# Image normalisation rewritten to work from the partial batch statistics with a per-image variance path, and the k_stack initialisation split into per-slice memsets

A Trainium2 kernel in raw Bass, reviewed for correctness before it was run.

## The reference

~~~python
import numpy as np
import jax
import jax.numpy as jnp
def _softmax(x, axis=-1):
    return jax.nn.softmax(x, axis=axis)
def _gelu(x):
    return jax.nn.gelu(x, approximate=True)
def _silu(x):
    return jax.nn.silu(x)
def _sigmoid(x):
    return jax.nn.sigmoid(x)
def _layernorm(x, axis=-1, eps=1e-05):
    m = jnp.mean(x, axis=axis, keepdims=True)
    v = jnp.var(x, axis=axis, keepdims=True)
    return (x - m) / jnp.sqrt(v + eps)
def _scatter_add(tgt, idx, src, axis=0):
    return tgt.at[idx].add(src)
def _segment_sum(src, seg, n):
    return jax.ops.segment_sum(src, seg, n)
kernel_name = 'mk_conv_attn_hybrid_d2_conv_nchw512_r4_e19f9f'
def setup_inputs(seed: int=0):
    np.random.seed(seed)
    _w = jnp.asarray
    def _rec_inputs():
        import jax
        import jax.numpy as jnp
        _gk = jax.random.key(seed)
        x = 7.22e-05 + 1 * jax.random.normal(jax.random.fold_in(_gk, 1), (16, 128, 16, 16), jnp.float32)
        return x
    x = _rec_inputs()
    def _L0_conv_setup():
        import jax, jax.numpy as jnp
        import numpy as np
        DN = ('NCHW', 'OIHW', 'NCHW')
        def conv3x3(x, w):
            return jax.lax.conv_general_dilated(x, w, (1, 1), [(1, 1), (1, 1)], dimension_numbers=DN)
        key = jax.random.key(seed)
        ks = jax.random.split(key, 5)
        N, C, H, W = (16, 128, 16, 16)
        fan = C * 3 * 3
        s = 1.0 / np.sqrt(fan)
        x = jax.random.normal(ks[0], (N, C, H, W), dtype=jnp.float32)
        Wq = jax.random.normal(ks[1], (C, C, 3, 3), dtype=jnp.float32) * s
        Wk = jax.random.normal(ks[2], (C, C, 3, 3), dtype=jnp.float32) * s
        Wv = jax.random.normal(ks[3], (C, C, 3, 3), dtype=jnp.float32) * s
        Wc = jax.random.normal(ks[4], (C, C, 3, 3), dtype=jnp.float32) * s
        gamma = jnp.ones((C,), dtype=jnp.float32)
        beta = jnp.zeros((C,), dtype=jnp.float32)
        return {'x': x, 'Wq': Wq, 'Wk': Wk, 'Wv': Wv, 'Wc': Wc, 'gamma': gamma, 'beta': beta}
    _L0_conv_all = _L0_conv_setup()
    _L0_conv_in = {k: v for k, v in _L0_conv_all.items() if k in ('Wq', 'Wk', 'Wv', 'Wc', 'gamma', 'beta')}
    del _L0_conv_all
    def _L1_attn_setup():
        import jax, jax.numpy as jnp
        import numpy as np
        S, R, DH = (8, 2, 16)
        key = jax.random.key(seed)
        ks = jax.random.split(key, 7)
        b, n, dim = (2, 512, 128)
        def w(k, i, o):
            return jax.random.normal(k, (i, o), dtype=jnp.float32) / np.sqrt(i)
        return {'x': jax.random.normal(ks[0], (b, n, dim), dtype=jnp.float32), 'wq_s': w(ks[1], dim, S * DH), 'wk_s': w(ks[2], dim, S * DH), 'wv_r': w(ks[3], dim, R * DH), 'wq_r': w(ks[4], dim, S * DH), 'wk_ret': w(ks[5], DH, DH), 'w_out': w(ks[6], S * DH, dim)}
    _L1_attn_all = _L1_attn_setup()
    _L1_attn_in = {k: v for k, v in _L1_attn_all.items() if k in ('wq_s', 'wk_s', 'wv_r', 'wq_r', 'wk_ret', 'w_out')}
    del _L1_attn_all
    def _L1_ffn_setup():
        import jax, jax.numpy as jnp
        import numpy as np
        D_MODEL = 128
        D_FF = 512
        NUM_EXPERTS = 8
        TOP_K = 2
        key = jax.random.key(seed)
        k_x, k_g, k_w1, k_w2 = jax.random.split(key, 4)
        x = jax.random.normal(k_x, (8, 1024, D_MODEL), dtype=jnp.float32)
        Wg = jax.random.normal(k_g, (D_MODEL, NUM_EXPERTS), dtype=jnp.float32) * (1.0 / np.sqrt(D_MODEL))
        W1 = jax.random.normal(k_w1, (NUM_EXPERTS, D_MODEL, D_FF), dtype=jnp.float32) * (1.0 / np.sqrt(D_MODEL))
        W2 = jax.random.normal(k_w2, (NUM_EXPERTS, D_FF, D_MODEL), dtype=jnp.float32) * (1.0 / np.sqrt(D_FF))
        return {'x': x, 'Wg': Wg, 'W1': W1, 'W2': W2}
    _L1_ffn_all = _L1_ffn_setup()
    _L1_ffn_in = {k: v for k, v in _L1_ffn_all.items() if k in ('Wg', 'W1', 'W2')}
    del _L1_ffn_all
    return {'x': x, 'L0_conv_Wq': _L0_conv_in['Wq'], 'L0_conv_Wk': _L0_conv_in['Wk'], 'L0_conv_Wv': _L0_conv_in['Wv'], 'L0_conv_Wc': _L0_conv_in['Wc'], 'L0_conv_gamma': _L0_conv_in['gamma'], 'L0_conv_beta': _L0_conv_in['beta'], 'L1_attn_wq_s': _L1_attn_in['wq_s'], 'L1_attn_wk_s': _L1_attn_in['wk_s'], 'L1_attn_wv_r': _L1_attn_in['wv_r'], 'L1_attn_wq_r': _L1_attn_in['wq_r'], 'L1_attn_wk_ret': _L1_attn_in['wk_ret'], 'L1_attn_w_out': _L1_attn_in['w_out'], 'L1_ffn_Wg': _L1_ffn_in['Wg'], 'L1_ffn_W1': _L1_ffn_in['W1'], 'L1_ffn_W2': _L1_ffn_in['W2']}
def reference(x, L0_conv_Wq, L0_conv_Wk, L0_conv_Wv, L0_conv_Wc, L0_conv_gamma, L0_conv_beta, L1_attn_wq_s, L1_attn_wk_s, L1_attn_wv_r, L1_attn_wq_r, L1_attn_wk_ret, L1_attn_w_out, L1_ffn_Wg, L1_ffn_W1, L1_ffn_W2):
    import jax
    import jax.numpy as jnp
    def _L0_conv_ref(x, Wq, Wk, Wv, Wc, gamma, beta):
        import jax, jax.numpy as jnp
        import numpy as np
        DN = ('NCHW', 'OIHW', 'NCHW')
        def conv3x3(x, w):
            return jax.lax.conv_general_dilated(x, w, (1, 1), [(1, 1), (1, 1)], dimension_numbers=DN)
        C = x.shape[1]
        q = conv3x3(x, Wq)
        k = conv3x3(x, Wk)
        v = conv3x3(x, Wv)
        att = jnp.einsum('nchw,mchw->nmhw', q, k) / jnp.sqrt(jnp.float32(C))
        att = jax.nn.softmax(att, axis=1)
        virt = jnp.einsum('nmhw,mchw->nchw', att, v)
        mu = jnp.mean(virt, axis=(1, 2, 3), keepdims=True)
        var = jnp.var(virt, axis=(1, 2, 3), keepdims=True)
        virt = (virt - mu) * jax.lax.rsqrt(var + 1e-05)
        virt = virt * gamma[None, :, None, None] + beta[None, :, None, None]
        virt = jax.nn.relu(virt)
        virt = conv3x3(virt, Wc)
        return x + virt
    def _L1_attn_ref(x, wq_s, wk_s, wv_r, wq_r, wk_ret, w_out):
        import jax, jax.numpy as jnp
        import numpy as np
        S, R, DH = (8, 2, 16)
        b, n, dim = x.shape
        scale = DH ** (-0.5)
        sq = (x @ wq_s).reshape(b, n, S, DH).transpose(0, 2, 1, 3) * scale
        sk = (x @ wk_s).reshape(b, n, S, DH).transpose(0, 2, 1, 3)
        rv = (x @ wv_r).reshape(b, n, R, DH).transpose(0, 2, 1, 3)
        search_sim = jnp.einsum('bsid,bsjd->bsij', sq, sk)
        search_attn = jax.nn.softmax(search_sim, axis=-1)
        retrieved = jnp.einsum('bsij,brjd->bsird', search_attn, rv)
        rq = (x @ wq_r).reshape(b, n, S, DH).transpose(0, 2, 1, 3) * scale
        rk = retrieved @ wk_ret
        retrieval_sim = jnp.einsum('bsid,bsird->bsir', rq, rk)
        retrieval_attn = jax.nn.softmax(retrieval_sim, axis=-1)
        out = jnp.einsum('bsir,bsird->bsid', retrieval_attn, retrieved)
        out = out.transpose(0, 2, 1, 3).reshape(b, n, S * DH)
        return out @ w_out
    def _L1_ffn_ref(x, Wg, W1, W2):
        import jax, jax.numpy as jnp
        import numpy as np
        D_MODEL = 128
        D_FF = 512
        NUM_EXPERTS = 8
        TOP_K = 2
        B, S, D = x.shape
        E = Wg.shape[-1]
        router_logits = jnp.einsum('bsd,de->bse', x, Wg)
        top_logits, top_idx = jax.lax.top_k(router_logits, TOP_K)
        top_w = jax.nn.softmax(top_logits, axis=-1)
        combine = jnp.sum(jax.nn.one_hot(top_idx, E, dtype=x.dtype) * top_w[..., None], axis=-2)
        xt = x.reshape(B * S, D)
        cw = combine.reshape(B * S, E)
        out = jnp.zeros_like(xt)
        for e in range(E):
            h = jax.nn.silu(xt @ W1[e]) @ W2[e]
            out = out + cw[:, e:e + 1] * h
        return out.reshape(B, S, D)
    def _gn(v, G=32, eps=1e-05):
        B_, C_, H_, W_ = v.shape
        g = v.reshape(B_, G, C_ // G, H_, W_)
        m = jnp.mean(g, axis=(2, 3, 4), keepdims=True)
        s = jnp.var(g, axis=(2, 3, 4), keepdims=True)
        return ((g - m) / jnp.sqrt(s + eps)).reshape(v.shape)
    def _ln_c(v, eps=1e-06):
        m = jnp.mean(v, axis=1, keepdims=True)
        s = jnp.var(v, axis=1, keepdims=True)
        return (v - m) / jnp.sqrt(s + eps)
    def _ln_t(v, eps=1e-05):
        m = jnp.mean(v, axis=-1, keepdims=True)
        s = jnp.var(v, axis=-1, keepdims=True)
        return (v - m) / jnp.sqrt(s + eps)
    def _to_tokens(v):
        B_, C_, H_, W_ = v.shape
        return v.reshape(B_, C_, H_ * W_).transpose(0, 2, 1)
    def _from_tokens(t, like):
        B_, C_, H_, W_ = like.shape
        return t.transpose(0, 2, 1).reshape(B_, C_, H_, W_)
    x = _L0_conv_ref(x, L0_conv_Wq, L0_conv_Wk, L0_conv_Wv, L0_conv_Wc, L0_conv_gamma, L0_conv_beta)
    t = _to_tokens(x)
    t = t + _L1_attn_ref(_ln_t(t), L1_attn_wq_s, L1_attn_wk_s, L1_attn_wv_r, L1_attn_wq_r, L1_attn_wk_ret, L1_attn_w_out)
    t = t + _L1_ffn_ref(_ln_t(t), L1_ffn_Wg, L1_ffn_W1, L1_ffn_W2)
    x = _from_tokens(t, x)
    return x
_drawn_inputs = setup_inputs
def setup_inputs(seed=0):
    import zlib
    import numpy as np
    out = dict(_drawn_inputs(seed))
    spreads = {'L0_conv_gamma': (1.0, 0.2), 'L0_conv_beta': (0.0, 0.1)}
    factors = {}
    for name, (base, spread) in spreads.items():
        noise = np.random.default_rng([zlib.crc32(name.encode()), seed]).standard_normal(out[name].shape)
        drawn = base * np.exp(spread * noise) if base else spread * noise
        out[name] = jnp.asarray(drawn.astype(out[name].dtype))
    for name, factor in factors.items():
        out[name] = (out[name] * factor).astype(out[name].dtype)
    return out
~~~

## The kernel before

This version passed the check below.

Parts that the change does not touch are left out, as marked.

~~~python
from contextlib import ExitStack
import concourse.bass as bass
from concourse import mybir
F32 = mybir.dt.float32
F32R = mybir.dt.float32r
I32 = mybir.dt.int32
BF16 = mybir.dt.bfloat16
ALU = mybir.AluOpType
ACT = mybir.ActivationFunctionType
AX = mybir.AxisListType
P = 128
NI, HW = 16, 16
PIX = HW * HW
TOK = NI * PIX
PAD = HW + 2
CH = 512
NCH = TOK // CH
G = CH // P
TAPS = [(dy, dx) for dy in range(3) for dx in range(3)]
NEG = -1.0e30
EPS = 1e-5
NE = 8
CAP = TOK
TILES = (2 * TOK + NE * (CH - 1)) // CH
SPARE = TILES - 2 * TOK // CH
ROW = P + 4
W_AT, ID_AT = P, P + 1
BLANKED_EARLY = 5
# ... lines 29 to 42 left out
def conv_attention(nc, sb, sem, bank, pad_h, pad_l, resid, virt, ident, wc_h, wc_l, x_chwn, x_cnhw, w_qkv, w_c, stats, ones,
                   power, ret_blocks, late_loads, d_wkretT, consts, f_w1, f_w2, w_split, x_slots, resid_loaded, blank,
                   blanked):
    NS = NCH // 2
    ROWC = PAD * NI
    KX = 3 * P
    ORDER = (1, 2, 0, 3)
    scale = float(P) ** -0.5
    with ExitStack() as ctx:
# ... lines 52 to 173 left out
        def _(pool):
            for edge in (0, HW + 1):
                pool.memset(x_raw[:, edge], 0.0).then_inc(edge_zeroed, 1)
            for half in (v_h, v_l):
                columns = half[:, :, :, :, :].rearrange("p s t u (w n) -> p (s t u) w n", n=NI)
                pool.memset(f32(columns[:, :, 0:PAD:PAD - 1, :]), 0.0).then_inc(edge_zeroed, 1)
            pool.memset(ident[:, :], 0.0).then_inc(ident_zeroed, 1)
            pool.memset(ret_blocks[:, :], 0.0).then_inc(blocks_zeroed, 1)
            pool.memset(power[:, :], -0.5)
# ... lines 183 to 328 left out
        def _(dve):
# ... lines 330 to 340 left out
            def middle(n):
                dve.wait_ge(w_loaded[n + 1], 16)
                need(dve, u_ready, 3 + 2 * (n - 1) if n else 0)
                nc.vector.tensor_tensor(g_sum, taps(n, 0), taps(n, 2), ALU.add).then_inc(u_steps, 1)
                dve.wait_ge(u_steps, 3 * n + 1)
                nc.vector.tensor_tensor(u_mid[:, 0], g_sum, taps(n, 1), ALU.add).then_inc(u_steps, 1)
                nc.vector.tensor_tensor(u_mid[:, 1], g_sum, taps(n, 1), ALU.subtract).then_inc(u_steps, 1)
            def outer_low(n):
                dve.wait_ge(u_high, 3 + 2 * (n - 1) + 1)
# ... lines 350 to 355 left out
            def mixed_halves(sc, j):
# ... lines 357 to 359 left out
                need(dve, y_ready, done)
                nc.vector.scalar_tensor_tensor(y_even, ps_m[2][:, :], 0.5, m_one, ALU.mult, ALU.add).then_inc(halves, 1)
                nc.vector.scalar_tensor_tensor(y_odd, ps_m[2][:, :], -0.5, m_one, ALU.mult, ALU.add).then_inc(halves, 1)
            def even_rows(sc, j):
                at = 2 * (3 * sc + j)
# ... lines 365 to 367 left out
                nc.vector.tensor_tensor(qkv[:, :, j, 0:CH // 2], y_even.rearrange("p (u f) -> p u f", u=2),
                                        ps_m[0][:, :].rearrange("p (u f) -> p u f", u=2), ALU.add).then_inc(y_ready, 1)
            def odd_rows(sc, j):
                at = 2 * (3 * sc + j)
# ... lines 372 to 380 left out
            def shift(c):
# ... lines 382 to 386 left out
                dve.wait_ge(masked, c + 1)
                nc.vector.tensor_reduce(row_max[:, :], scores[:, :, :], AX.X, ALU.max).then_inc(maxed, 1)
                dve.wait_ge(maxed, c + 1)
                nc.vector.tensor_tensor(scores[:, :, :], scores[:, :, :],
                                        row_max[:, :].unsqueeze(2).broadcast_to([P, G, P]), ALU.subtract
                                        ).then_inc(shifted, 1)
            def divide(c):
                dve.wait_ge(a_exp, c + 1)
                nc.vector.tensor_reduce(row_sum[:, :], expd[:, :, :], AX.X, ALU.add).then_inc(summed, 1)
                dve.wait_ge(summed, c + 1)
                nc.vector.reciprocal(row_inv[:, :], row_sum[:, :]).then_inc(inverted, 1)
# ... lines 398 to 402 left out
            def store_virt(c):
                dve.wait_ge(a_out, c + 1)
                nc.vector.tensor_copy(virt[:, :, 2 * c:2 * c + 2, :],
                                      ps_o[:, :].rearrange("p (h w n) -> p n h w", h=2, w=HW)).then_inc(virt_ready, 1)
            def image_stats(sc):
                dve.wait_ge(virt_ready, 2 * sc + 2)
                for n in range(NI):
                    nc.vector.bn_stats(stats[:, n, sc], virt[:, n, 4 * sc:4 * sc + 4].rearrange("p h w -> p (h w)"))
            dve.wait_ge(u_high, 1)
            nc.vector.tensor_tensor(u_l[:, 0, 0], taps(0, 0), f32(u_h[:, 0, 0]), ALU.subtract).then_inc(u_ready, 1)
            mix(0)
            mix(1)
# ... lines 415 to 421 left out
            dve.wait_ge(u_high, 3)
            nc.vector.tensor_tensor(u_l[:, 0, 3], taps(0, 2), f32(u_h[:, 0, 3]), ALU.subtract).then_inc(u_ready, 1)
            mix_low(0, 3)
            middle(1)
# ... lines 426 to 469 left out
        def _(pe):
            U_NEEDED = {(0, 0): 1, (0, 1): 2, (0, 2): 2, (0, 3): 3, (1, 0): 5, (1, 1): 5, (1, 2): 5, (1, 3): 5,
# ... lines 472 to 490 left out
            def score(c):
                pe.wait_ge(y_ready, 6 * (c // 2) + 4)
                need(pe, masked, c)
                for g in range(G):
                    part = slice(g * P, (g + 1) * P)
                    last = pe.matmul(ps_s[:, part], qkv[:, c % 2, 0, part], qkv[:, c % 2, 1, part], start=True, stop=True)
                last.then_inc(a_scores, 1)
            def turn_v(c):
                pe.wait_ge(y_ready, 6 * (c // 2) + 6)
                need(pe, v_tok_ready, c)
                for g in range(G):
                    last = pe.transpose(ps_vt[:, g * P:(g + 1) * P], qkv[:, c % 2, 2, g * P:(g + 1) * P], ident[:, :])
                last.then_inc(v_turned, 1)
            def turn(c):
                pe.wait_ge(probs_ready, c + 1)
                need(pe, probs_t_ready, c)
                for g in range(G):
                    last = pe.transpose(ps_pt[:, g * P:(g + 1) * P], probs[:, g, :], ident[:, :])
                last.then_inc(probs_turned, 1)
            def attend(c):
# ... lines 511 to 513 left out
                for g in range(G):
                    last = pe.matmul(ps_o[:, g * P:(g + 1) * P], v_tok[:, g, :], probs_t[:, g, :],
                                     start=True, stop=True)
                last.then_inc(a_out, 1)
            pe.wait_ge(edge_zeroed, 4)
# ... lines 519 to 521 left out
                for j in range(3):
                    for at, t in enumerate(order(sc, j)):
                        convolve(sc, j, t)
                        step = 4 * j + at
                        if sc:
                            if step == 1:
                                turn_v(c)
                                turn(c)
                            if step == 3:
                                attend(c)
                            if step == 4:
                                turn_v(c + 1)
                                turn(c + 1)
                            if step == 6:
                                attend(c + 1)
                        if step == 9:
                            score(c + 2)
                score(c + 3)
            turn(NCH - 2)
            turn_v(NCH - 2)
            attend(NCH - 2)
            turn_v(NCH - 1)
            turn(NCH - 1)
            attend(NCH - 1)
def image_norm(nc, sb, sem, bank, pad_h, pad_l, stats, gb, ones, power, norm_a, norm_b):
    with ExitStack() as ctx:
        chan = sb("chan", [P, NI, 2], where=ctx)
        off = sb("off", [P, NI], where=ctx)
        spread = sb("spread", [P, NI], where=ctx)
        mu = sb("mu", [P, NI], where=ctx)
        var = sb("var", [P, NI], where=ctx)
        border2_zeroed = sem("border2_zeroed")
        chan_done = sem("chan_done")
        mean_summed = sem("mean_summed")
        b_steps = sem("b_steps")
        var_summed = sem("var_summed")
        rstd_done = sem("rstd_done")
        block = ctx.enter_context(nc.Block())
        @block.gpsimd
        def _(pool):
            for pad in (pad_h, pad_l):
                grid = pad[:, :].rearrange("p (n h w) -> p n h w", n=NI, h=PAD)
                pool.memset(f32(grid[:, :, 0:PAD:PAD - 1, :]), 0.0).then_inc(border2_zeroed, 1)
                pool.memset(f32(grid[:, :, 1:PAD - 1, 0:PAD:PAD - 1]), 0.0).then_inc(border2_zeroed, 1)
            pool.wait_ge(b_steps, 4)
            pool.tensor_tensor(norm_a[:, :], var[:, :], power[:, :], ALU.pow).then_inc(rstd_done, 1)
        @block.vector
        def _(dve):
            for n in range(NI):
                nc.vector.bn_aggr(chan[:, n, :], stats[:, n].rearrange("p c s -> p (c s)")).then_inc(chan_done, 1)
            dve.wait_ge(mean_summed, 1)
            nc.vector.tensor_copy(mu[:, :], bank[0][:, 0:NI]).then_inc(b_steps, 1)
            dve.wait_ge(b_steps, 1)
            nc.vector.tensor_tensor(off[:, :], chan[:, :, 0], mu[:, :], ALU.subtract).then_inc(b_steps, 1)
            dve.wait_ge(b_steps, 2)
            nc.vector.tensor_tensor(spread[:, :], off[:, :], off[:, :], ALU.mult).then_inc(b_steps, 1)
            dve.wait_ge(b_steps, 3)
            nc.vector.tensor_tensor(off[:, :], spread[:, :], chan[:, :, 1], ALU.add).then_inc(var_summed, 1)
            dve.wait_ge(var_summed, 2)
            nc.vector.tensor_scalar(var[:, :], bank[1][:, 0:NI], EPS, None, ALU.add).then_inc(b_steps, 1)
            dve.wait_ge(rstd_done, 1)
            nc.vector.tensor_scalar(norm_a[:, :], norm_a[:, :], gb[:, 0:1], None, ALU.mult).then_inc(b_steps, 1)
            dve.wait_ge(b_steps, 5)
            nc.vector.tensor_tensor(off[:, :], mu[:, :], norm_a[:, :], ALU.mult).then_inc(b_steps, 1)
            dve.wait_ge(b_steps, 6)
            nc.vector.tensor_scalar(norm_b[:, :], off[:, :], -1.0, gb[:, 1:2], ALU.mult, ALU.add).then_inc(b_steps, 1)
        @block.tensor
        def _(pe):
            pe.wait_ge(chan_done, NI)
            pe.matmul(bank[0][:, 0:NI], ones[:, :], chan[:, :, 0], start=True, stop=True).then_inc(mean_summed, 1)
            pe.wait_ge(var_summed, 1)
            pe.matmul(bank[1][:, 0:NI], ones[:, :], off[:, :], start=True, stop=True).then_inc(var_summed, 1)
def token_attention(nc, ctx, block, sb, sem, bank, pad_h, pad_l, resid, virt, ident, wc_h, wc_l, norm_a, norm_b, power, wq, wk,
                    wvr, wqr_t, ret_blocks, wout, wg, qk_rows, consts, tile_list, out, x_slots, scattered,
                    listed, resid_loaded, blank, blanked):
    S, D = 8, 16
    NP = S // 2
    NR = 160
    RV = 34
    RVW = 96
    t_chunk = sb("t_chunk", [P, CH], where=ctx)
    z_tok = sb("z_tok", [P, G, P], where=ctx)
    zt = sb("zt", [P, CH], where=ctx)
    zt_h = sb("zt_h", [P, CH], F32R, ctx)
    zt_l = sb("zt_l", [P, CH], F32R, ctx)
    wq_h = sb("wq_h", [P, P], F32R, ctx)
    wq_l = sb("wq_l", [P, P], F32R, ctx)
    wk_h = sb("wk_h", [P, P], F32R, ctx)
    wk_l = sb("wk_l", [P, P], F32R, ctx)
    w_tok = sb("w_tok", [P, NR], where=ctx)
    qk = sb("qk", [P, 4, CH], F32R, ctx)
    k_h, k_l, q_h, q_l = (qk[:, n] for n in range(4))
    q_stack = sb("q_stack", [P, 2, NP, CH], F32R, ctx)
    k_stack = sb("k_stack", [P, 2, S, CH], F32R, ctx)
    rvx = sb("rvx", [P, 2, G, RVW], where=ctx)
    r_query = virt[:, :].rearrange("p n h w -> p (n h w)").rearrange("p (g j f) -> p g j f", j=G, f=P)
# ... lines 618 to 713 left out
    LATE_TAPS = {4: range(0, 2), 5: range(2, 3), 6: range(3, 4), 7: range(4, 6)}
    STACK = 16 * 9
    RS, LS = 10, 3
    FIRST, MIDDLE, LAST_BUT_ONE, LAST = range(4)
    STEPS = 14
    def stage_of(g):
        return {0: FIRST, NCH - 2: LAST_BUT_ONE, NCH - 1: LAST}.get(g, MIDDLE)
    IMAGE_A, IMAGE_B = NCH - 1, NCH
# ... lines 722 to 742 left out
    def _(sp):
        def stack(g, ring):
# ... lines 745 to 747 left out
            def fill_k(b):
                at = slice(b * PIX, (b + 1) * PIX)
                for slot, n in enumerate((0, 0, 1)):
                    src = qk_rows[bass.ds(g, 1), n, :, at].rearrange("g (p a r) t -> a r (g p) t", p=NP, a=2)
                    for a in range(2):
                        row = 32 * slot + D * a
                        sp.dma_start(f32(k_stack[row:row + D, ring, a:S:2, at]), src[a]).then_inc(stacked[b], 16)
            def fill_q(b):
                at = slice(b * PIX, (b + 1) * PIX)
                for slot, n in enumerate((2, 3, 2)):
                    src = qk_rows[bass.ds(g, 1), n, :, at].rearrange("g (p r) t -> r (g p) t", p=NP)
                    sp.dma_start(f32(q_stack[32 * slot:32 * slot + 32, ring, :, at]), src
                                 ).then_inc(stacked[b], 16)
            sp.wait_ge(k_ready, g + 1)
            bounce(0, k_bounced)
            sp.wait_ge(q_ready, g + 1)
            bounce(2, q_bounced)
            sp.wait_ge(k_bounced, 16 * (g + 1))
            fill_k(0)
            sp.wait_ge(q_bounced, 16 * (g + 1))
            fill_q(0)
            fill_k(1)
            fill_q(1)
        for e in range(BLANKED_EARLY, NE + 1):
            blank_expert(sp, x_slots, blank, e).then_inc(blanked, 16)
        sp.wait_ge(stack_init, 2)
        stack(0, 0)
        stack(1, 1)
        with sp.Fori(1, NCH // 2) as pair:
            stack(2 * pair, 0)
            stack(2 * pair + 1, 1)
    @block.gpsimd
    def _(pool):
        pool.memset(rvx[:, :, :, 2 * D:RVW], 1.0).then_inc(c_consts, 1)
        pool.memset(rows[:, :, :, :, W_AT:ROW], 0.0).then_inc(c_consts, 1)
        pool.memset(f32(k_stack[:, :, :, :]), 0.0).then_inc(stack_init, 1)
        pool.memset(f32(m_split[:, :, :, :]), 0.0).then_inc(stack_init, 1)
        def rstd(n):
            pool.wait_ge(ln_steps, LS * n + 3)
            pool.tensor_tensor(ln_rstd[:, :], ln_var[:, :], power[:, 0:G], ALU.pow).then_inc(ln_power, 1)
        ones_rows = f32(k_stack[96:100].rearrange("p r s t -> p (r s) t"))
        pool.wait_ge(stack_init, 2)
        pool.memset(ones_rows[0:2, 0:2 * S:2], 1.0).then_inc(ones_made, 1)
        pool.wait_ge(ones_made, 1)
        pool.memset(ones_rows[:, 1:2 * S:2], 1.0).then_inc(ones_made, 1)
        pool.wait_ge(ones_made, 2)
        rstd(0)
        pool.wait_ge(ln_power, 1)
        pool.memset(ones_rows[0:2, 1:2 * S:2], 0.0).then_inc(ones_made, 1)
        pool.wait_ge(ones_made, 3)
        rstd(1)
        def copy_rows(u, ring):
            at = tiles_of(u)
            pool.wait_ge(z_ready, tail_norm(u) + 1)
            pool.tensor_copy(rows[:, ring, 1, at, 0:P], rows[:, ring, 0, at, 0:P]).then_inc(rows_copied, 1)
            for k in range(2):
                ids = consts["y_row"][:, k, chunk_of(u) * G + at.start:chunk_of(u) * G + at.stop]
                pool.tensor_copy(rows[:, ring, k, at, ID_AT:ID_AT + 1].bitcast(I32), ids.unsqueeze(2)
                                 ).then_inc(rows_copied, 1)
        def scatter(u, ring, halves=(0, 1)):
            if u == 0:
                pool.wait_ge(blanked, 16 * (NE + 1))
            pool.wait_ge(rows_copied, 3 * u + 3)
            pool.wait_ge(rows_ready, 2 * u + 2)
            for k in halves:
                for j in numbers(u):
                    pool.indirect_dma_start(
                        out=x_slots[:, :],
                        out_offset=bass.IndirectOffsetOnAxis(ap=slot_of[:, ring, k, j:j + 1], axis=0),
                        in_=rows[:, ring, k, j, :], in_offset=None).then_inc(scattered[ring], 16)
        rstd(2)
        for g in range(1, NCH):
            rstd(tail_norm(g - 1))
            copy_rows(g - 1, (g - 1) % 2)
            if g + 2 < NCH:
                rstd(2 * g + 2)
            if g >= 2:
                scatter(g - 2, g % 2)
        scatter(NCH - 2, 0, (0,))
        rstd(tail_norm(IMAGE_A))
        scatter(NCH - 2, 0, (1,))
        rstd(tail_norm(IMAGE_B))
        copy_rows(IMAGE_A, 1)
        scatter(IMAGE_A, 1)
# ... lines 832 to 834 left out
    def _(act):
        def normalise(n):
            nc.scalar.activation(virt[:, n], virt[:, n], ACT.Relu, scale=norm_a[:, n:n + 1],
                                 bias=norm_b[:, n:n + 1]).then_inc(y_done, 1)
        def high(n):
            act.wait_ge(y_done, n + 1)
            nc.scalar.activation(img_h[:, n, 1:1 + HW, 1:1 + HW], virt[:, n], ACT.Copy).then_inc(y_high, 1)
        def image_pair(pair):
            for n in (2 * pair, 2 * pair + 1):
# ... lines 844 to 847 left out
        image_pair(1)
        nc.scalar.activation(wq_h[:, :], wq[:, :], ACT.Copy, scale=float(D) ** -0.5).then_inc(wa_high, 1)
        nc.scalar.activation(wk_h[:, :], wk[:, :], ACT.Copy).then_inc(wa_high, 1)
        for pair in range(2, 6):
# ... lines 852 to 1001 left out
    def _(dve):
# ... lines 1003 to 1010 left out
        nc.vector.scalar_tensor_tensor(wq_l[:, :], wq[:, :], float(D) ** -0.5, f32(wq_h[:, :]), ALU.mult,
                                       ALU.subtract).then_inc(wa_ready, 1)
        dve.wait_ge(wa_high, 2)
        nc.vector.tensor_tensor(wk_l[:, :], wk[:, :], f32(wk_h[:, :]), ALU.subtract).then_inc(wa_ready, 1)
        nc.vector.tensor_tensor(w_tok[:, P:P + D], wvr[:, 0:D], wvr[:, D:2 * D], ALU.subtract
                                ).then_inc(w_tok_ready, 1)
# ... lines 1017 to 1023 left out
        def add_conv(g, src=ps_conv):
            dve.wait_ge(conv_done, g + 1)
            need(dve, t_turned, g)
            nc.vector.tensor_tensor(t_chunk[:, :], src[:, :], chunk(resid, g), ALU.add).then_inc(t_ready, 1)
        def norm_stats(n, kept, u):
            g, at = (u, slice(0, G)) if kept is t_kept else (chunk_of(u), tiles_of(u))
# ... lines 1030 to 1038 left out
            dve.wait_ge(ln_steps, LS * n + 2)
            nc.vector.tensor_scalar(ln_var[:, :], ln_mv[:, :, 1], EPS, None, ALU.add).then_inc(ln_steps, 1)
        def normalise(n, dst, g, tiles=range(G)):
            dve.wait_ge(ln_power, n + 1)
# ... lines 1043 to 1046 left out
        def low_zt(g):
            dve.wait_ge(zt_steps, 2 * g + 2)
            nc.vector.tensor_tensor(zt_l[:, :], zt[:, :], f32(zt_h[:, :]), ALU.subtract).then_inc(zt_ready, 1)
        def low_k(g):
            dve.wait_ge(k_high, g + 1)
            nc.vector.tensor_tensor(k_l, ps_conv[:, :], f32(k_h), ALU.subtract).then_inc(k_ready, 1)
        def low_q(g):
            dve.wait_ge(q_high, g + 1)
            nc.vector.tensor_tensor(q_l, ps_x[:, :], f32(q_h), ALU.subtract).then_inc(q_ready, 1)
        def row_max(g, b, s):
            dve.wait_ge(s_done, 2 * S * g + S * b + s + 1)
            nc.vector.tensor_reduce(s_max[:, :, s], ps_s[s % 2][:, :].rearrange("p (a j) -> p a j", a=2), AX.X,
                                    ALU.max).then_inc(max_done, 1)
        def split_max(g, b):
# ... lines 1061 to 1064 left out
            dve.wait_ge(max_done, S * image + S)
            nc.vector.tensor_scalar(s_neg[:, :, :], s_max[:, :, :], -1.0, None, ALU.mult).then_inc(m_steps, 1)
            dve.wait_ge(m_steps, 3 * image + 1)
            nc.vector.tensor_copy(high, minus).then_inc(m_steps, 1)
            dve.wait_ge(m_steps, 3 * image + 2)
            nc.vector.tensor_tensor(low, minus, f32(high), ALU.subtract).then_inc(m_steps, 1)
        def place_max(g, b, ring, src=ps_x):
            dve.wait_ge(m_turned, 2 * g + b + 1)
            for p in (0, 1):
                nc.vector.tensor_copy(q_stack[96:100, ring, p, b * PIX:(b + 1) * PIX],
                                      src[32 * p:32 * p + 4, 0:PIX]).then_inc(m_even, 1)
        def retrieve(g, b, part):
            r = ret[:, b].rearrange("p s i f -> p i s f")
            diff, value1, total = r[:, :, :, 0:D], r[:, :, :, D:2 * D], r[:, :, :, 2 * D]
# ... lines 1079 to 1081 left out
            if part == 0:
                need(dve, ret_steps, base)
                dve.wait_ge(ret_copied, 2 * (2 * g + b) + 2)
                nc.vector.reciprocal(r_inv[:, :, :], total).then_inc(ret_steps, 1)
                nc.vector.tensor_tensor(prod[:, :, :, :], diff, query, ALU.mult).then_inc(ret_steps, 1)
                dve.wait_ge(ret_steps, base + 2)
                nc.vector.tensor_reduce(sim[:, :, :], prod[:, :, :, :], AX.X, ALU.add).then_inc(ret_steps, 1)
                dve.wait_ge(ret_steps, base + 3)
                nc.vector.tensor_tensor(sim[:, :, :], sim[:, :, :], r_inv[:, :, :], ALU.mult
                                        ).then_inc(ret_steps, 1)
            if part == 1:
# ... lines 1093 to 1098 left out
                nc.vector.tensor_tensor(prod[:, :, :, :], diff, r_gate[:, :, :].unsqueeze(3).broadcast_to(wide),
                                        ALU.mult).then_inc(ret_steps, 1)
            if part == 2:
                dve.wait_ge(ret_steps, base + 7)
# ... lines 1103 to 1106 left out
                nc.vector.tensor_tensor(o_tok[:, 2 * b:2 * b + 2, :].rearrange("p i (s d) -> p i s d", s=S),
                                        prod[:, :, :, :], r_inv[:, :, :].unsqueeze(3).broadcast_to(wide),
                                        ALU.mult).then_inc(ret_steps, 2)
        def add_attention(u):
            dve.wait_ge(out_done, u + 1)
            kept = chunk(resid, chunk_of(u))[:, columns(u)]
            nc.vector.tensor_tensor(kept, turn_bank(u)[:, columns(u)], kept, ALU.add).then_inc(t2_kept, 1)
        def normalise_t2(u, ring):
            need(dve, scattered[ring], 2 * G * 16 * (chunk_of(u) // 2))
            normalise(tail_norm(u), rows[:, ring, 0, :, 0:P], chunk_of(u), numbers(u))
        def route(u, ring, part):
            base = STEPS * u
            at = tiles_of(u)
# ... lines 1120 to 1141 left out
            if part == 2:
# ... lines 1143 to 1146 left out
                nc.vector.tensor_tensor(consts["counted"][:, u + 1:u + 2, :].rearrange("p g e -> p (g e)"),
                                        consts["counted"][:, u:u + 1, :].rearrange("p g e -> p (g e)"),
                                        chunk_count[:, :], ALU.add).then_inc(counted, 1)
                step(nc.vector.tensor_tensor(gap[:, at], best[:, 1, at], best[:, 0, at], ALU.subtract), 14)
        def place(u, ring, src=ps_x):
# ... lines 1152 to 1157 left out
            nc.vector.tensor_tensor(spots[:, :, at, :].rearrange("p k j e -> p k (j e)"),
                                    hot[:, :, at, :].rearrange("p k j e -> p k (j e)"),
                                    spot[:, at, :].rearrange("p j e -> p (j e)").unsqueeze(1).broadcast_to(
                                        [P, 2, n * NE]), ALU.mult).then_inc(spot_read, 1)
            dve.wait_ge(gap_exp, u + 1)
            need(dve, scattered[ring], 2 * G * 16 * (chunk_of(u) // 2))
            nc.vector.tensor_scalar(share_sum[:, at], gap_e[:, at], 1.0, None, ALU.add).then_inc(spot_read, 1)
            dve.wait_ge(spot_read, 4 * u + 2)
            with nc.allow_low_precision(reason="row numbers, whole and below 2**24"):
# ... lines 1167 to 1171 left out
            dve.wait_ge(spot_read, 4 * u + 4)
            nc.vector.tensor_tensor(share[:, 1], share[:, 0], gap_e[:, at], ALU.mult).then_inc(rows_ready, 1)
        def body(g, ring, stage):
            for s in range(S):
# ... lines 1176 to 1286 left out
        with nc.allow_low_precision(reason="counts of at most eight"):
            nc.vector.tensor_reduce(n_tiles[:, :], past[:, :], AX.X, ALU.add).then_inc(list_steps, 1)
        dve.wait_ge(list_steps, 2)
        nc.vector.tensor_scalar(consts["list_cols"][:, 1:2], n_tiles[:, :], -float(CH), float(CAP), ALU.mult, ALU.add
# ... lines 1291 to 1295 left out
        nc.vector.scalar_tensor_tensor(tile_list[:, :], ps_pv[0][0:2, 0:TILES], consts["list_cap"][:, 0:1],
                                       consts["list_add"][:, :], ALU.min, ALU.add).then_inc(listed, 1)
    @block.tensor
    def _(pe):
# ... lines 1300 to 1474 left out
        def last_body():
# ... lines 1476 to 1506 left out
            retrieve(g, 1, S - 1, ring)
        pe.matmul(ps_x[:, 0:P], wqr_t[:, :], ret_blocks[:, :], start=True, stop=True).then_inc(folded, 1)
        conv_taps(0, range(9))
        conv_taps(1, range(0, 3), ps_s[0])
        pe.wait_ge(w_tok_ready, 3)
        head_turn(0)
        conv_taps(1, range(3, 9), ps_s[0])
        head_turn_back(0, 1)
        head_turn(1, ps_s[1])
        conv_taps(2, range(0, 2), ps_pv[0])
        pe.wait_ge(wa_ready, 2)
        head_k(0)
        head_q(0)
        conv_taps(2, range(2, 3), ps_pv[0])
        head_tokens(0)
        conv_taps(2, range(3, 4), ps_pv[0])
        pe.wait_ge(tok_copied, 4)
        head_turn_back(1, 2)
        conv_taps(2, range(4, 8), ps_pv[0])
        head_k(1)
        for s in range(S):
            scores(0, 0, s, 0)
            if s == 0:
                conv_taps(2, range(8, 9), ps_pv[0])
        turn_max(0, 0)
        pe.wait_ge(ones_made, 3)
        pe.wait_ge(t_ready, 3)
        for g in range(NCH - 1):
            body(g, g % 2, stage_of(g))
        last_body()
        tail_turn_back(IMAGE_A, 1)
        tail_turn(IMAGE_B)
        tail_route(IMAGE_A)
        tail_out(IMAGE_B)
        rank(IMAGE_A, ps_s[0])
        tail_turn_back(IMAGE_B, 1)
        tail_route(IMAGE_B)
        rank(IMAGE_B, ps_s[1])
        pe.wait_ge(counted, NCH + 1)
        pe.matmul(ps_st[0][0:NE, 0:2], consts["counted"][:, NCH + 1, :], consts["all_ones"][:, 0:2], start=True, stop=True
                  ).then_inc(list_sums, 1)
        pe.wait_ge(list_steps, 2)
        pe.matmul(ps_st[1][0:NE, 0:1], consts["upto"][:, :], n_tiles[:, :], start=True, stop=True
                  ).then_inc(list_sums, 1)
        pe.wait_ge(list_steps, 4)
        pe.matmul(ps_pv[0][0:2, 0:TILES], consts["list_cols"][:, :], done_by[:, :], start=True, stop=True
                  ).then_inc(list_sums, 1)
    return q_stack, k_stack
def experts(nc, block, sem, bank, pad_h, pad_l, q_stack, k_stack, virt, resid, ident, tile_list, listed, scattered,
            x_slots, w_split, y_slots, out):
    FB = 4
    XR = 8
    WR = 4
    AHEAD = 4
    NB = TILES
    last_row = NE * CAP + (SPARE - 1) * CH
    w_up = pad_h[:, 0:2 * WR * CH].rearrange("p (r n f) -> p r n f", r=WR, n=2)
    w_down = q_stack[:, :].rearrange("p b h f -> p (b h) f").rearrange("p (r n) f -> p r n f", r=WR)
    x_rows = f32(pad_l[:, 0:XR * G * ROW]).rearrange("p (r j f) -> p r j f", r=XR, j=G)
    z_h, z_l = k_stack[:, 0, 0:2], k_stack[:, 0, 2:4]
    hid_h, hid_l = k_stack[:, 0, 4:8], k_stack[:, 1, 0:4]
    spare = virt[:, :].rearrange("p n h w -> p (n h w)").rearrange("p (n f) -> p n f", n=NCH)
    hid, y_t = spare[:, 0:FB], spare[:, FB:FB + 2]
    y_rows = spare[:, FB + 2:FB + 4].rearrange("p r (j f) -> p r j f", j=G)
    y_homes = (f32(k_stack[:, 0]).rearrange("p a f -> p (a f)"), f32(pad_h[:, 0:TOK]))
    y_both = [home[:, i * 2 * CH:(i + 1) * 2 * CH] for home in y_homes for i in range(NCH // 2)]
    sums = resid[:, :].rearrange("p (n f) -> p n f", n=NCH)
# ... lines 1574 to 1726 left out
    def _(pe):
# ... lines 1728 to 1733 left out
        def up(t, f):
# ... lines 1735 to 1738 left out
            split_product(pe, ps_h[f][:, :], pieces(w_up[:, t % WR, 0], f), pieces(w_up[:, t % WR, 1], f),
                          z_h[:, t % 2], z_l[:, t % 2], True, True).then_inc(hidden, 1)
        def down(t, f):
            if f == 0:
# ... lines 1743 to 1767 left out
def mixed_kernel(nc, x_chwn, x_cnhw, w_qkv, w_c, gamma, beta, wqs, wks, wvr_d, wqrT, wkretT, wout_d,
                 wg_d, f_w1, f_w2, out, qk_rows, w_split, x_slots, y_slots):
    with ExitStack() as ctx:
        def sb(name, shape, dt=F32, where=ctx):
            return where.enter_context(nc.sbuf_tensor(name, shape, dt))
        def sem(name):
            return ctx.enter_context(nc.semaphore(name))
        bank = [ctx.enter_context(nc.psum_tensor(f"bank{i}", [P, CH], F32)) for i in range(8)]
        resid = sb("resid", [P, TOK])
        wc_h = sb("wc_h", [P, 9, P], F32R)
        wc_l = sb("wc_l", [P, 9, P], F32R)
        ident = sb("ident", [P, P])
        ones = sb("ones", [P, P])
        norm_a = sb("norm_a", [P, NI])
        norm_b = sb("norm_b", [P, NI])
        pad_h = sb("pad_h", [P, PAD * PAD * NI], F32R)
        pad_l = sb("pad_l", [P, PAD * PAD * NI], F32R)
        virt = sb("virt", [P, NI, HW, HW])
        gb = sb("gb", [P, 2])
        power = sb("power", [P, NI])
        wq = sb("wq", [P, P])
        wk = sb("wk", [P, P])
        wvr = sb("wvr", [P, 32])
        wqr_t = sb("wqr_t", [P, P])
        ret_blocks = sb("ret_blocks", [P, P])
        wout = sb("wout", [P, P])
        wg = sb("wg", [P, 8])
        consts = {
            "rank": sb("rank", [P, NE]), "first_row": sb("first_row", [P, NE]), "steps_of": sb("steps_of", [NE, NE]),
            "tile_no": sb("tile_no_f", [NE, TILES]), "y_row": sb("y_row", [P, 2, NCH * G], I32),
            "before": sb("before", [P, P], BF16), "upto": sb("upto", [NE, NE], BF16),
            "all_ones": sb("all_ones", [P, P], BF16), "counted": sb("counted_so_far", [P, NCH + 2, NE], BF16),
            "list_cols": sb("list_cols", [NE, 2], BF16), "list_add": sb("list_add", [2, TILES]),
            "list_cap": sb("list_cap", [2, 1]),
        }
        tile_list = sb("tile_list", [2, TILES], I32)
        listed = sem("listed")
        resid_loaded = sem("resid_loaded")
        blank = sb("blank", [P, G, ROW])
        blanked = sem("blanked")
        scattered = [sem("scattered0"), sem("scattered1")]
        late_loads = [(gb[:, 0:1], gamma), (gb[:, 1:2], beta), (wq[:, :], wqs), (wk[:, :], wks), (wvr[:, :], wvr_d),
                      (wqr_t[:, :], wqrT), (wout[:, :], wout_d), (wg[:, :], wg_d)]
        with ExitStack() as early:
            stats = sb("stats", [P, NI, NCH // 2, 6], where=early)
            conv_attention(nc, sb, sem, bank, pad_h, pad_l, resid, virt, ident, wc_h, wc_l, x_chwn, x_cnhw,
                           w_qkv, w_c, stats, ones, power, ret_blocks, late_loads, wkretT, consts, f_w1, f_w2, w_split,
                           x_slots, resid_loaded, blank, blanked)
            image_norm(nc, sb, sem, bank, pad_h, pad_l, stats, gb, ones, power, norm_a, norm_b)
        with ExitStack() as late:
            block = late.enter_context(nc.Block())
            q_stack, k_stack = token_attention(
                nc, late, block, sb, sem, bank, pad_h, pad_l, resid, virt, ident, wc_h, wc_l, norm_a, norm_b, power, wq,
                wk, wvr, wqr_t, ret_blocks, wout, wg, qk_rows, consts, tile_list, out, x_slots, scattered, listed,
                resid_loaded, blank, blanked)
            experts(nc, block, sem, bank, pad_h, pad_l, q_stack, k_stack, virt, resid, ident, tile_list, listed,
                    scattered, x_slots, w_split, y_slots, out)
_INS = ["x_chwn", "x_cnhw", "w_qkv", "w_c", "gamma", "beta", "wqs", "wks", "wvr", "wqrT", "wkretT", "wout", "wg",
        "w1", "w2"]
def kernel(x, L0_conv_Wq, L0_conv_Wk, L0_conv_Wv, L0_conv_Wc, L0_conv_gamma, L0_conv_beta, L1_attn_wq_s,
           L1_attn_wk_s, L1_attn_wv_r, L1_attn_wq_r, L1_attn_wk_ret, L1_attn_w_out, L1_ffn_Wg, L1_ffn_W1, L1_ffn_W2):
    import numpy as np
    import concourse.bacc as bacc
    from concourse.bass_utils import run_bass_kernel_spmd
    def taps(w):
        return np.asarray(w).transpose(1, 2, 3, 0).reshape(P, 9, P)
    x, w1, w2 = np.asarray(x), np.asarray(L1_ffn_W1), np.asarray(L1_ffn_W2)
    laid = [
        x.transpose(1, 2, 3, 0).reshape(P, HW, HW * NI), x.transpose(1, 0, 2, 3).reshape(P, TOK),
        np.stack([taps(w) for w in (L0_conv_Wq, L0_conv_Wk, L0_conv_Wv)], axis=1), taps(L0_conv_Wc),
        np.asarray(L0_conv_gamma).reshape(P, 1), np.asarray(L0_conv_beta).reshape(P, 1),
        np.asarray(L1_attn_wq_s), np.asarray(L1_attn_wk_s), np.asarray(L1_attn_wv_r),
        np.asarray(L1_attn_wq_r).T, np.asarray(L1_attn_wk_ret).T, np.asarray(L1_attn_w_out),
# ... lines 1841 to 1844 left out
    for name, a in zip(_INS, laid):
        arrays[f"in_{name}"] = np.ascontiguousarray(a)
        args.append(nc.dram_tensor(f"in_{name}", a.shape, mybir.dt.from_np(a.dtype), kind="ExternalInput").ap())
    args.append(nc.dram_tensor("out", (P, NCH * G, P), F32, kind="ExternalOutput").ap())
    args.append(nc.dram_tensor("qk_rows", (NCH, 4, P, CH), F32, kind="Internal").ap())
    args.append(nc.dram_tensor("w_split", (NE, P, 4, CH), F32, kind="Internal").ap())
    args.append(nc.dram_tensor("x_slots", (NE * CAP + SPARE * CH, ROW), F32, kind="Internal").ap())
    args.append(nc.dram_tensor("y_slots", (2 * TOK, P), F32, kind="Internal").ap())
    mixed_kernel(nc, *args)
    r = run_bass_kernel_spmd(nc, [arrays], core_ids=[0])
    rows = r.results[0]["out"].reshape(P, NI, PIX // P, P)
    return np.ascontiguousarray(rows.transpose(1, 3, 2, 0).reshape(NI, P, HW, HW))
~~~

## The change

The normalisation of the virtual images drops the sixteen `bn_aggr` calls. It takes the eight partial means and M2 values per image straight from `stats`, averages the means over channels with one matmul, and forms the variance as a short column with one image per partition. GpSimd then raises only sixteen values to the power, and a diagonal matmul spreads the result back over all channels. The zeroing of `k_stack` and the writing of its rows of ones become short contiguous memsets, so that no single GpSimd instruction is long, and the semaphore targets are scaled to match.

~~~diff
--- before.py
+++ after.py
@@ -542,56 +542,80 @@
             attend(NCH - 2)
             turn_v(NCH - 1)
             turn(NCH - 1)
             attend(NCH - 1)
-def image_norm(nc, sb, sem, bank, pad_h, pad_l, stats, gb, ones, power, norm_a, norm_b):
+def image_norm(nc, sb, sem, bank, pad_h, pad_l, ident, stats, gb, ones, power, norm_a, norm_b):
     with ExitStack() as ctx:
-        chan = sb("chan", [P, NI, 2], where=ctx)
-        off = sb("off", [P, NI], where=ctx)
-        spread = sb("spread", [P, NI], where=ctx)
-        mu = sb("mu", [P, NI], where=ctx)
-        var = sb("var", [P, NI], where=ctx)
+        parts = NCH
+        part_mean = stats[:, :, :, 1::3]
+        part_m2 = stats[:, :, :, 2::3]
+        off = sb("off", [P, NI, NCH // 2, 2], where=ctx)
+        spread = sb("spread", [P, NI, NCH // 2, 2], where=ctx)
+        total = sb("total", [P, NI], where=ctx)
+        mean_sum = sb("mean_sum", [P, NI], where=ctx)
+        mu_gain = sb("mu_gain", [P, NI], where=ctx)
+        var = sb("var", [NI, 1], where=ctx)
+        rstd = sb("rstd", [NI, 1], where=ctx)
+        diagonal = sb("diagonal", [NI, NI], where=ctx)
         border2_zeroed = sem("border2_zeroed")
-        chan_done = sem("chan_done")
         mean_summed = sem("mean_summed")
         b_steps = sem("b_steps")
+        spread_ready = sem("spread_ready")
         var_summed = sem("var_summed")
+        var_ready = sem("var_ready")
         rstd_done = sem("rstd_done")
+        diagonal_ready = sem("diagonal_ready")
+        rstd_spread = sem("rstd_spread")
         block = ctx.enter_context(nc.Block())
         @block.gpsimd
         def _(pool):
             for pad in (pad_h, pad_l):
                 grid = pad[:, :].rearrange("p (n h w) -> p n h w", n=NI, h=PAD)
                 pool.memset(f32(grid[:, :, 0:PAD:PAD - 1, :]), 0.0).then_inc(border2_zeroed, 1)
                 pool.memset(f32(grid[:, :, 1:PAD - 1, 0:PAD:PAD - 1]), 0.0).then_inc(border2_zeroed, 1)
-            pool.wait_ge(b_steps, 4)
-            pool.tensor_tensor(norm_a[:, :], var[:, :], power[:, :], ALU.pow).then_inc(rstd_done, 1)
+            pool.wait_ge(var_ready, 1)
+            pool.tensor_tensor(rstd[:, :], var[:, :], power[0:NI, 0:1], ALU.pow).then_inc(rstd_done, 1)
         @block.vector
         def _(dve):
-            for n in range(NI):
-                nc.vector.bn_aggr(chan[:, n, :], stats[:, n].rearrange("p c s -> p (c s)")).then_inc(chan_done, 1)
+            each = mean_sum[:, :].unsqueeze(2).broadcast_to([P, NI, parts])
+            off_n = off[:, :, :, :].rearrange("p n c h -> p n (c h)")
+            spread_n = spread[:, :, :, :].rearrange("p n c h -> p n (c h)")
             dve.wait_ge(mean_summed, 1)
-            nc.vector.tensor_copy(mu[:, :], bank[0][:, 0:NI]).then_inc(b_steps, 1)
+            nc.vector.tensor_reduce(mean_sum[:, :], bank[0][:, 0:NI * parts].rearrange("p (n k) -> p n k", k=parts),
+                                    AX.X, ALU.add).then_inc(b_steps, 1)
             dve.wait_ge(b_steps, 1)
-            nc.vector.tensor_tensor(off[:, :], chan[:, :, 0], mu[:, :], ALU.subtract).then_inc(b_steps, 1)
+            nc.vector.scalar_tensor_tensor(off_n, each, -1.0 / parts,
+                                           part_mean.rearrange("p n c h -> p n (c h)"), ALU.mult, ALU.add
+                                           ).then_inc(b_steps, 1)
             dve.wait_ge(b_steps, 2)
-            nc.vector.tensor_tensor(spread[:, :], off[:, :], off[:, :], ALU.mult).then_inc(b_steps, 1)
+            nc.vector.tensor_tensor(spread_n, off_n, off_n, ALU.mult).then_inc(b_steps, 1)
             dve.wait_ge(b_steps, 3)
-            nc.vector.tensor_tensor(off[:, :], spread[:, :], chan[:, :, 1], ALU.add).then_inc(var_summed, 1)
-            dve.wait_ge(var_summed, 2)
-            nc.vector.tensor_scalar(var[:, :], bank[1][:, 0:NI], EPS, None, ALU.add).then_inc(b_steps, 1)
+            nc.vector.scalar_tensor_tensor(off_n, part_m2.rearrange("p n c h -> p n (c h)"), float(parts) / (HW * HW),
+                                           spread_n, ALU.mult, ALU.add).then_inc(b_steps, 1)
+            dve.wait_ge(b_steps, 4)
+            nc.vector.tensor_reduce(total[:, :], off_n, AX.X, ALU.add).then_inc(spread_ready, 1)
+            nc.vector.tensor_scalar(mu_gain[:, :], mean_sum[:, :], -1.0 / parts, None, ALU.mult).then_inc(b_steps, 1)
+            dve.wait_ge(var_summed, 1)
+            nc.vector.tensor_scalar(var[:, :], bank[1][0:NI, 0:1], 1.0 / parts, EPS, ALU.mult, ALU.add
+                                    ).then_inc(var_ready, 1)
             dve.wait_ge(rstd_done, 1)
-            nc.vector.tensor_scalar(norm_a[:, :], norm_a[:, :], gb[:, 0:1], None, ALU.mult).then_inc(b_steps, 1)
-            dve.wait_ge(b_steps, 5)
-            nc.vector.tensor_tensor(off[:, :], mu[:, :], norm_a[:, :], ALU.mult).then_inc(b_steps, 1)
+            nc.vector.tensor_scalar(diagonal[:, :], ident[0:NI, 0:NI], rstd[:, 0:1], None, ALU.mult
+                                    ).then_inc(diagonal_ready, 1)
+            dve.wait_ge(rstd_spread, 1)
+            nc.vector.tensor_scalar(norm_a[:, :], bank[2][:, 0:NI], gb[:, 0:1], float(P), ALU.mult, ALU.mult
+                                    ).then_inc(b_steps, 1)
             dve.wait_ge(b_steps, 6)
-            nc.vector.tensor_scalar(norm_b[:, :], off[:, :], -1.0, gb[:, 1:2], ALU.mult, ALU.add).then_inc(b_steps, 1)
+            nc.vector.tensor_tensor(mean_sum[:, :], mu_gain[:, :], norm_a[:, :], ALU.mult).then_inc(b_steps, 1)
+            dve.wait_ge(b_steps, 7)
+            nc.vector.tensor_scalar(norm_b[:, :], mean_sum[:, :], gb[:, 1:2], None, ALU.add).then_inc(b_steps, 1)
         @block.tensor
         def _(pe):
-            pe.wait_ge(chan_done, NI)
-            pe.matmul(bank[0][:, 0:NI], ones[:, :], chan[:, :, 0], start=True, stop=True).then_inc(mean_summed, 1)
-            pe.wait_ge(var_summed, 1)
-            pe.matmul(bank[1][:, 0:NI], ones[:, :], off[:, :], start=True, stop=True).then_inc(var_summed, 1)
+            pe.matmul(bank[0][:, 0:NI * parts], ones[:, :], part_mean.rearrange("p n c h -> p (n c) h"), start=True,
+                      stop=True).then_inc(mean_summed, 1)
+            pe.wait_ge(spread_ready, 1)
+            pe.matmul(bank[1][0:NI, 0:1], total[:, :], ones[:, 0:1], start=True, stop=True).then_inc(var_summed, 1)
+            pe.wait_ge(diagonal_ready, 1)
+            pe.matmul(bank[2][:, 0:NI], ones[0:NI, :], diagonal[:, :], start=True, stop=True).then_inc(rstd_spread, 1)
 def token_attention(nc, ctx, block, sb, sem, bank, pad_h, pad_l, resid, virt, ident, wc_h, wc_l, norm_a, norm_b, power, wq, wk,
                     wvr, wqr_t, ret_blocks, wout, wg, qk_rows, consts, tile_list, out, x_slots, scattered,
                     listed, resid_loaded, blank, blanked):
     S, D = 8, 16
@@ -769,9 +793,9 @@
             fill_k(1)
             fill_q(1)
         for e in range(BLANKED_EARLY, NE + 1):
             blank_expert(sp, x_slots, blank, e).then_inc(blanked, 16)
-        sp.wait_ge(stack_init, 2)
+        sp.wait_ge(stack_init, 2 * S + 1)
         stack(0, 0)
         stack(1, 1)
         with sp.Fori(1, NCH // 2) as pair:
             stack(2 * pair, 0)
@@ -779,23 +803,25 @@
     @block.gpsimd
     def _(pool):
         pool.memset(rvx[:, :, :, 2 * D:RVW], 1.0).then_inc(c_consts, 1)
         pool.memset(rows[:, :, :, :, W_AT:ROW], 0.0).then_inc(c_consts, 1)
-        pool.memset(f32(k_stack[:, :, :, :]), 0.0).then_inc(stack_init, 1)
+        for ring, s in [(ring, s) for ring in range(2) for s in range(S)]:
+            pool.memset(f32(k_stack[:, ring, s, :]), 0.0).then_inc(stack_init, 1)
         pool.memset(f32(m_split[:, :, :, :]), 0.0).then_inc(stack_init, 1)
         def rstd(n):
             pool.wait_ge(ln_steps, LS * n + 3)
             pool.tensor_tensor(ln_rstd[:, :], ln_var[:, :], power[:, 0:G], ALU.pow).then_inc(ln_power, 1)
         ones_rows = f32(k_stack[96:100].rearrange("p r s t -> p (r s) t"))
-        pool.wait_ge(stack_init, 2)
-        pool.memset(ones_rows[0:2, 0:2 * S:2], 1.0).then_inc(ones_made, 1)
-        pool.wait_ge(ones_made, 1)
-        pool.memset(ones_rows[:, 1:2 * S:2], 1.0).then_inc(ones_made, 1)
-        pool.wait_ge(ones_made, 2)
+        pool.wait_ge(stack_init, 2 * S + 1)
+        for part in range(0, 2 * S, 2):
+            pool.memset(ones_rows[0:2, part], 1.0).then_inc(ones_made, 1)
+            pool.memset(ones_rows[:, part + 1], 1.0).then_inc(ones_made, 1)
+        pool.wait_ge(ones_made, 2 * S)
         rstd(0)
         pool.wait_ge(ln_power, 1)
-        pool.memset(ones_rows[0:2, 1:2 * S:2], 0.0).then_inc(ones_made, 1)
-        pool.wait_ge(ones_made, 3)
+        for part in range(1, 2 * S, 2):
+            pool.memset(ones_rows[0:2, part], 0.0).then_inc(ones_made, 1)
+        pool.wait_ge(ones_made, 3 * S)
         rstd(1)
         def copy_rows(u, ring):
             at = tiles_of(u)
             pool.wait_ge(z_ready, tail_norm(u) + 1)
@@ -1528,9 +1554,9 @@
             scores(0, 0, s, 0)
             if s == 0:
                 conv_taps(2, range(8, 9), ps_pv[0])
         turn_max(0, 0)
-        pe.wait_ge(ones_made, 3)
+        pe.wait_ge(ones_made, 3 * S)
         pe.wait_ge(t_ready, 3)
         for g in range(NCH - 1):
             body(g, g % 2, stage_of(g))
         last_body()
@@ -1812,9 +1838,9 @@
             stats = sb("stats", [P, NI, NCH // 2, 6], where=early)
             conv_attention(nc, sb, sem, bank, pad_h, pad_l, resid, virt, ident, wc_h, wc_l, x_chwn, x_cnhw,
                            w_qkv, w_c, stats, ones, power, ret_blocks, late_loads, wkretT, consts, f_w1, f_w2, w_split,
                            x_slots, resid_loaded, blank, blanked)
-            image_norm(nc, sb, sem, bank, pad_h, pad_l, stats, gb, ones, power, norm_a, norm_b)
+            image_norm(nc, sb, sem, bank, pad_h, pad_l, ident, stats, gb, ones, power, norm_a, norm_b)
         with ExitStack() as late:
             block = late.enter_context(nc.Block())
             q_stack, k_stack = token_attention(
                 nc, late, block, sb, sem, bank, pad_h, pad_l, resid, virt, ident, wc_h, wc_l, norm_a, norm_b, power, wq,
~~~

## The check

The check is the build for the chip, then a run in the instruction-level simulator with its race detector on. The run must end, and the outputs must be finite and agree with the reference within bounds. The ways it can end:

A. it passes
B. a data race: two accesses to the same memory (SBUF, PSUM or DRAM) that nothing orders, a PSUM bank conflict among them
C. a semaphore race: a wait that different increments can meet, or an increment or clear that is not ordered with a wait and can change what the wait sees
D. deadlock or hang: instructions wait on each other for ever, whether the build finds the cycle, the simulator stops, or the run times out
E. NaN or inf turns up in an output or on the way
F. wrong values: finite, but they differ from the reference by more than the check allows
G. a read of memory that was never written or still holds another tile's data, or an access out of bounds
H. the build refuses the kernel: no space, an operand or instruction that the hardware rules do not allow, or a check of the builder such as low-precision accumulation
I. the chip stops the program with an error

## The review, before the run

**Algebra of the norm.** `NCH` is 8, so `parts` is 8: four `bn_stats` calls per image, each with an even and an odd half of 32 pixels. `stats[:, :, :, 1::3]` takes fields 1 and 4, and `2::3` takes 2 and 5. If the fields are count, mean and count times variance, then `float(parts) / (HW * HW)` = 1/32 turns M2 into a variance.

In the old code `ones` averaged over channels, so it holds 1/P. `mean_sum` is therefore 8·mu, and `-1.0 / parts` gives `off = mean_k - mu`. `total` sums var_k + off² over eight parts, the matmul with `ones[:, 0:1]` averages over channels, and `1.0 / parts` finishes the variance. The third matmul gives rstd/P and `float(P)` restores it. `norm_b` is `mu_gain*norm_a + beta` with `mu_gain = -mu`. All of this matches the reference.

**Layouts.** The strides of `part_mean` are 24, 6 and 3 with two halves. `(c h)` merges because 6 = 2·3, and `(n c)` because 24 = 4·6. The matmul streams 64×2 = 128 columns in n, c, h order, and the reduce reads them as `(n k)` with k=8, the same order. The 128 fp32 columns fit one bank. The variance matmul has `total` [128,16] against [128,1] and gives [16,1]. The spread matmul has [16,128] against [16,16] and gives [128,16].

**Order inside the norm.**
- `b_steps` reaches 1 to 4 through the reduce, `off`, `spread` and the second `off`. `mu_gain` makes 5, `norm_a` 6 and the product 7. The waits are 1, 2, 3, 4, 6 and 7, and each needs every earlier increment.
- `off` is overwritten only after wait 3, when `spread` has read it.
- `mean_sum` is overwritten only after wait 6, when `mu_gain` (5) has read it.
- `total` to PE goes through `spread_ready`, `bank[1]` to DVE through `var_summed`, and `var` to GpSimd through `var_ready`.
- `rstd` returns through `rstd_done`, `diagonal` reaches PE through `diagonal_ready`, and `bank[2]` reaches DVE through `rstd_spread`.
- Each of the three banks has one write followed by one ordered read, so no PE/DVE collision is possible. The wait chain has no cycle.

**Across blocks.** PE now reads `stats` with no wait, although DVE wrote it in the previous block through `bn_stats` without an increment. The old `bn_aggr` relied on the same boundary. `norm_a` and `norm_b` already pass from DVE to ACT across a block end with no semaphore, so the block end drains and joins all engines. `power`, `gb`, `ident` and `ones` are finished in the earlier block.

**k_stack counts.** With S=8, sixteen memsets plus `m_split` make 17 = `2 * S + 1`, which both visible waits use. The ones loop gives 8·2 = 16 = `2 * S`, and the clearing loop adds 8, giving 24 = `3 * S`. The PE wait is raised to 24.

The pieces inside each loop are disjoint contiguous rows, so the dropped wait between even and odd slices is not needed. Clearing `ones_rows[0:2, part]` follows the wait for 16. The stack DMAs write partitions 0 to 95 only, away from 96 to 99. The final pattern is unchanged: even slices hold ones in rows 96 and 97, odd slices in 98 and 99. A `stack_init` wait in hidden code is the one thing not visible. DVE work behind `ln_power` is still safe, because `rstd(0)` follows GpSimd's wait for 17.

**Build.** The additions are about 1.3 KiB per partition in a scope where the much larger convolution buffers are already freed, and a net three semaphores. All operands of the norm start at partition 0, and no DVE instruction takes two PSUM inputs. A strided 3-D moving operand into a flat output should be accepted, since only the element count has to match.

**Least trust.** The assumed field order of `bn_stats` and M2 as an unnormalised sum deserve the least trust, because `bn_aggr` used to hide both. The factor 1/32 and the offsets 1, 4 and 2, 5 are consistent with six fields holding two triples.

Chances: A 0.82, B 0.04, C 0.02, D 0.01, E 0.01, F 0.05, G 0.01, H 0.04, I 0.00.

Forecast: A

## The result

The version passed the check. It also gave the right result on a Trainium2 chip.

## Which parts matter

Each of these was run through the same check:

- the change without its part at lines 789 to 797 (from `pool.wait_ge(stack_init, 2)`) of the kernel before: failed with a data race ("RaceCondition: Serialization hazard (Pool instruction with Q7 core 6 writing SBUF partitions 96-111 then Pool instruction with Q7 core 0 writing SBUF partitions 96-111): the earlier instruction is Pool instruction #109 and engine Pool is only synchronized with Pool instructions through #94 when the current instruction issues; two Q7 cores both reading, or both writing, the same 16 SBUF partitions at the same time can corrupt data and hang the Pool engine (seen on trn2 hardware). Make the Pool engine wait for the earlier instruction's completion before it")

## Why

**The Pool waits around the rows of ones.** The change turns one zeroing memset of `k_stack` into sixteen, and `m_split` makes seventeen increments of `stack_init`. The new `pool.wait_ge(stack_init, 2 * S + 1)` asks for all 17. After it come memsets on `ones_rows`, which starts at partition 96.

The run with the old lines 789 to 797 put back decides why this wait matters. `pool.wait_ge(stack_init, 2)` was then met after two of seventeen memsets. The detector reported that Pool was synchronized only through #94 while #109 was outstanding. The gap of 15 equals 17 − 2, which fits #109 being the last memset of the seventeen if Pool instructions are numbered in the order of issue.

The message calls this a serialization hazard. Q7 core 6 writes partitions 96-111 for the earlier memset, and Q7 core 0 writes the same group for the one that follows. By its wording, the test is the group of 16 partitions and the core, not the bytes. If #109 is the `m_split` memset, the two writes do not share a tensor at all. The same wait also keeps a late zero from landing on a one, since both write rows 96 to 99 of `k_stack`.

**The fences further down.** `rstd(0)` and `rstd(1)` write the full-height `ln_rstd`, so by the same rule core 6 serves partitions 96-111 for them. Each group of short memsets is closed off from them:
- `pool.wait_ge(ones_made, 2 * S)` stands before `rstd(0)`.
- `pool.wait_ge(ln_power, 1)` stands before the clearing loop.
- `pool.wait_ge(ones_made, 3 * S)` stands before `rstd(1)`.

The first loop gives 16 increments and the second 8, so 16 and 24 mean that every memset has finished. Leaving the targets at 2 and 3 with the new loops would have let `rstd` start beside unfinished memsets (not run).

**No wait between even and odd slices.** The old code had `pool.wait_ge(ones_made, 1)` there. In the new loop `ones_rows[0:2, part]` and `ones_rows[:, part + 1]` both start at partition 96. By the core number in the message, one core serves both. They also write different slices.

**Readers of the pattern.** SP waits for 17 before its first stack DMA and writes rows 0 to 95. PE waits with `pe.wait_ge(ones_made, 3 * S)`. In the run with the part left out, the old lines give only three increments of `ones_made`, so this wait for 24 could not have been met. The race was reported first, and that hang was not reached.

**The norm.** `b_steps` climbs to 8, and each wait needs all increments issued before it, so `off` and `mean_sum` are overwritten only after their readers. Each hop between engines inside the block has a semaphore of its own (the first matmul reads `stats` across the block boundary, with no wait), and banks 0, 1 and 2 each have one write and one ordered read. The factors agree: `-1.0 / parts` undoes the sum of eight means, `float(parts) / (HW * HW)` is 1/32 for halves of 32 pixels, and `float(P)` undoes the 1/P in `ones`. The comparison with the reference, in the simulator and on the chip, supports the assumed order of the `bn_stats` fields.

**Not settled.** No run leaves out the norm rewrite or the split of the zeroing memset alone. No timing is shown. Whether the removed even/odd wait is unnecessary on every run on a chip rests on the detector's rule and one correct result.

## On a chip

A simulator pass alone leaves open how the Q7 cores overlap on silicon between Pool instructions with no wait between them; the Trainium skill's GPSIMD Engine Reference says consecutive Pool instructions do not hold the cores back from each other. Here a run on a Trainium2 chip gave the right result, which settles the values for that run but not every possible overlap.

## The review in hindsight

The forecast of A was right. The steps that decided it were the counts 17, 16 and 24 against the waits, and the trace of `b_steps` through 7 together with the scale factors.

There is one real flaw. The review wrote "The pieces inside each loop are disjoint contiguous rows, so the dropped wait between even and odd slices is not needed." It assumed that disjoint bytes are enough for two Pool instructions. The failing run shows a stricter rule: two Q7 cores may not write the same 16 partitions at once.

The conclusion holds, but it needs a second reason beside the disjoint bytes. All the short memsets start at partition 96 and so fall to one core, while the full-height Pool work on either side is fenced by `stack_init`, `ones_made` and `ln_power`. The slices `ones_rows[0:2, part]` and `ones_rows[:, part + 1]` show the common start. The review checked the wait for 17 as a sum and used it for the DVE work behind `ln_power`, but did not say which hazard between Pool instructions it closes.

## What to carry to other kernels

When one Pool instruction is split into several, recount the target of every wait on its semaphore from the increments due at that point, including waits on Pool itself. By its message, the detector refuses two Pool instructions in which different Q7 cores both read, or both write, the same 16 partitions with no wait between them, and the message speaks of partitions, not bytes. So compare start partitions wherever a short memset in the middle of the partitions stands next to a full-height one. Disjoint addresses alone do not close that question.
